# A change to a kernel

A Trainium2 kernel in Tile for eight cores. Each change is traced through the code before it is run; then its result is given, and at the end why.

## The inputs

From the reference program:

~~~python
kernel_name = 'mk_conv_preact_d2_conv_nchw384_d61436'
def setup_float32(seed: int = 0):
    np.random.seed(seed)
    _w = jnp.asarray
    def _rec_inputs():
        import jax
        import jax.numpy as jnp
        _gk = jax.random.key(0)
        x = -0.0003483 + 1 * jax.random.normal(jax.random.fold_in(_gk, 1), (1, 384, 192, 192), jnp.float32)
        return x
    x = _rec_inputs()
    def _L0_conv_setup():
        import jax, jax.numpy as jnp
        import numpy as np
        from jax import lax
        DIM = 384
        HEADS = 8
        DS = 2
        def _topk_softmax(attn, kk):
            idx = lax.top_k(attn, kk)[1]
            mask = jax.nn.one_hot(idx, attn.shape[-1], dtype=attn.dtype).sum(-2)
            return jax.nn.softmax(jnp.where(mask > 0, attn, -jnp.inf), axis=-1)
        key = jax.random.key(0)
        ks = jax.random.split(key, 6)
        d = DIM
        x = jax.random.normal(ks[0], (1, d, 192, 192), jnp.float32)
        w_qkv = jax.random.normal(ks[1], (3 * d, d), jnp.float32) * 0.02
        b_qkv = jnp.zeros((3 * d,), jnp.float32)
        w_dw = jax.random.normal(ks[2], (3 * d, 1, 3, 3), jnp.float32) * 0.1
        b_dw = jnp.zeros((3 * d,), jnp.float32)
        w_proj = jax.random.normal(ks[3], (d, d), jnp.float32) * 0.02
        b_proj = jnp.zeros((d,), jnp.float32)
        temperature = jnp.ones((HEADS, 1, 1), jnp.float32)
        a1 = jnp.array([0.2], jnp.float32)
        a2 = jnp.array([0.2], jnp.float32)
        a3 = jnp.array([0.2], jnp.float32)
        a4 = jnp.array([0.2], jnp.float32)
        return {'x': x, 'w_qkv': w_qkv, 'b_qkv': b_qkv, 'w_dw': w_dw, 'b_dw': b_dw, 'w_proj': w_proj, 'b_proj': b_proj, 'temperature': temperature, 'a1': a1, 'a2': a2, 'a3': a3, 'a4': a4}
    _L0_conv_all = _L0_conv_setup()
    _L0_conv_in = {k: v for k, v in _L0_conv_all.items() if k in ('w_qkv', 'b_qkv', 'w_dw', 'b_dw', 'w_proj', 'b_proj', 'temperature', 'a1', 'a2', 'a3', 'a4', )}
    del _L0_conv_all
    def _L1_conv_setup():
        import jax, jax.numpy as jnp
        import numpy as np
        STRIDE = 1
        PAD = 3
        def _dwconv(x, w, stride, pad):
            C = x.shape[1]
            return jax.lax.conv_general_dilated(x, w, window_strides=(stride, stride), padding=[(pad, pad), (pad, pad)], dimension_numbers=('NCHW', 'OIHW', 'NCHW'), feature_group_count=C)
        key = jax.random.key(0)
        k1, k2 = jax.random.split(key)
        x = jax.random.normal(k1, (16, 384, 64, 64), dtype=jnp.float32)
        k_sz = 7
        fan_out = 1 * k_sz * k_sz
        std = np.sqrt(2.0 / fan_out).astype(np.float32)
        weight = jax.random.normal(k2, (384, 1, k_sz, k_sz), dtype=jnp.float32) * std
        return {'x': x, 'weight': weight}
    _L1_conv_all = _L1_conv_setup()
    _L1_conv_in = {k: v for k, v in _L1_conv_all.items() if k in ('weight', )}
    del _L1_conv_all
    return {
        "x": x,
        "L0_conv_w_qkv": _L0_conv_in["w_qkv"],
        "L0_conv_b_qkv": _L0_conv_in["b_qkv"],
        "L0_conv_w_dw": _L0_conv_in["w_dw"],
        "L0_conv_b_dw": _L0_conv_in["b_dw"],
        "L0_conv_w_proj": _L0_conv_in["w_proj"],
        "L0_conv_b_proj": _L0_conv_in["b_proj"],
        "L0_conv_temperature": _L0_conv_in["temperature"],
        "L0_conv_a1": _L0_conv_in["a1"],
        "L0_conv_a2": _L0_conv_in["a2"],
        "L0_conv_a3": _L0_conv_in["a3"],
        "L0_conv_a4": _L0_conv_in["a4"],
        "L1_conv_weight": _L1_conv_in["weight"],
    }
def setup_inputs():
    return {k: jnp.asarray(v).astype(jnp.bfloat16) for k, v in setup_float32(0).items()}
~~~

## The kernel

This version passes the check below. Parts that the changes do not touch are left out, as marked.

~~~python
import numpy as np
import ml_dtypes
import concourse.bass as bass
from concourse import mybir
from concourse.libnrt import ArmIdentity, get_dma_mask_from_physical
from concourse.kernels.custom_comms.mesh import tile_mesh_allgather_device, tile_mesh_alltoall_device
BF = mybir.dt.bfloat16
F32 = mybir.dt.float32
ALU = mybir.AluOpType
ACTF = mybir.ActivationFunctionType
AX = mybir.AxisListType
GROUPS = [list(range(8))]
NPX = 12 * 192 * 192
KS = (24, 32, 36, 38)
SEGS = ((0, 1, 2), (2, 3, 4, 5), (5, 6, 7))
BLKS = ((0, 1, 2), (1, 2, 3, 4), (3, 4, 5))
SOFF = (0, 3, 7)
BOFF = (0, 192, 448)
def input_shard_spec():
    return {"L1_conv_weight": (("core_a", "core_b", "hbm"), None, None, None)}
class Pack:
    def __init__(self):
        self.parts, self.n = {}, 0
    def add(self, name, a):
        a = np.asarray(a, np.float64)
        p, shape = a.shape[0], a.shape[1:]
        w = int(np.prod(shape))
        self.parts[name] = (p, shape, self.n, a.reshape(p, w))
        self.n += w
    def array(self, dt):
        out = np.zeros((128, self.n))
        for p, _, o, a in self.parts.values():
            out[:p, o:o + a.shape[1]] = a
        return np.ascontiguousarray(out).astype(dt)
    def view(self, tile, name):
        p, shape, o, a = self.parts[name]
        v = tile[0:p, o:o + a.shape[1]]
        if len(shape) == 2:
            v = v.rearrange("p (a b) -> p a b", a=shape[0])
        return v
def kernel(tc, ins, outs):
    nc = tc.nc
    pid = nc.partition_id()
    x = ins["x"][:, :, :, :].rearrange("o c h w -> (o c) h w")
    xk = x.rearrange("(k p) h w -> p k h w", p=128)
    ch = np.arange(384)
    ind = np.zeros((128, 3, 32)); indT = np.zeros((32, 3, 128))
    ind[ch % 128, ch // 128, ch // 12] = 1
    indT[ch // 12, ch // 128, ch % 128] = 1
    perm = np.zeros((49, 49))
    idx = np.arange(49).reshape(7, 7)
    for k in range(4):
        for o_, i_ in zip(idx.ravel(), np.rot90(idx, k).ravel()):
            perm[i_, o_] += 0.25
    segm = np.zeros((128, 10)); oh48 = np.zeros((128, 3, 48)); same = np.zeros((128, 7, 128)); hsel = np.zeros((8, 3, 128))
    pairs = [(a, t) for t in range(3) for a in range(3) if set(SEGS[a]) & set(SEGS[t])]
    for t in range(3):
        for p in range(128):
            c = 128 * t + p
            segm[p, SOFF[t] + SEGS[t].index(c // 48)] = 1
            oh48[p, t, c % 48] = 1
            hsel[c // 48, t, p] = 1
    for i, (a, t) in enumerate(pairs):
        same[:, i, :] = ((128 * a + np.arange(128))[:, None] // 48) == ((128 * t + np.arange(128))[None, :] // 48)
    hmask = np.ones((104, 2)); hmask[0:4, 0] = 0; hmask[100:104, 1] = 0
    upw = np.zeros((96, 192)); upw[np.arange(192) // 2, np.arange(192)] = 1
# ... lines 67 to 79 stand in the diff
    Ad = nc.dram_tensor("Ad", [48, AW], BF)
    Td = nc.dram_tensor("Td", [104, 48, 728], BF)
    NCH = 8
    CC = 48 // NCH
    Od = nc.dram_tensor("Od", [48, 192, 192], BF)
    Ld = nc.dram_tensor("Ld", [8, 48, 192 * 192], BF)
    const = tc.sbuf_pool(name="const", bufs=1)
    cp = const.__enter__()
    s1c = tc.sbuf_pool(name="s1", bufs=1)
    s1 = s1c.__enter__()
    ET = mybir.EngineType
    msc = tc.manual_schedule(engines={ET.PE, ET.DVE, ET.Activation, ET.Pool, ET.SP})
    msc.__enter__()
    cb = cp.tile([128, CB.n], BF, name="cb")
    cf = cp.tile([128, CF.n], F32, name="cf")
    ce = s1.tile([128, CE.n], F32, name="ce", tag="pool")
# ... lines 96 to 101 stand in the diff
    b_d = cp.tile([128, 18], BF, name="b_d")
    dw = cp.tile([128, 9, 9], BF, name="dw")
    b_pj = cp.tile([1, 384], BF, name="b_pj")
    tmp8 = cp.tile([8, 1], BF, name="tmp8")
    a_b = cp.tile([128, 4], BF, name="a_b")
    wq = ins["L0_conv_w_qkv"][:, :].rearrange("(t p) c -> p t c", p=128)
    with nc.allow_non_contiguous_dma(reason="small"):
        nc.scalar.dma_start(out=cb[:], in_=t_cb[:, :])
# ... lines 110 to 133 stand in the diff
    nc.vector.memset(ones32[:], 1.0)
    nc.vector.memset(onesb[:], 1.0)
    nc.vector.memset(mhalf[:], -0.5)
    psp_c = tc.psum_pool(name="psp", bufs=2)
    psp = psp_c.__enter__()
    def bankA(dt=F32):
        return psp.tile([128, 2, 512] if dt == F32 else [128, 2, 1024], dt, name="pa", tag="pa")
    def bankB(dt=F32):
        return psp.tile([128, 2, 512] if dt == F32 else [128, 2, 1024], dt, name="pb", tag="pb")
    dg = cp.tile([128, 81, 64], BF, name="dg")
    nc.gpsimd.tensor_tensor(out=dg[:], in0=ey64.unsqueeze(1).broadcast_to([128, 81, 64]),
                            in1=dw[:].rearrange("p t f -> p (t f)").unsqueeze(2).broadcast_to([128, 81, 64]), op=ALU.mult)
    pt = bankB(BF)
    nc.tensor.transpose(pt[0:49, 0, 0:48], w7[:], ey[0:48, 0:48])
    w7T = cp.tile([49, 48], BF, name="w7T")
    nc.vector.tensor_copy(out=w7T[:], in_=pt[0:49, 0, 0:48])
    p7 = bankB()
    nc.tensor.matmul(p7[0:48, 0, 0:49], w7T[:], perm_t, start=True, stop=True)
    Asb = s1.tile([48, 207, 7], BF, name="Asb", tag="xsT")
    nc.vector.memset(Asb[:], 0.0)
    for d in range(7):
        nc.vector.tensor_copy(out=Asb[:, 103 + 3 - d, :], in_=p7[0:48, 0, 7 * d:7 * d + 7])
    nc.sync.dma_start(out=Ad[:, :], in_=Asb[:].rearrange("c u d -> c (u d)"))
    Adh = Ad[:, :].tensor
    xc = xs_[:, :, 2:26, :].rearrange("p k h w -> p k (h w)")
    ps1 = bankA()
    n = 0
    for k in range(3):
        for i in range(36):
            nc.tensor.matmul(ps1[:, 0, 0:32], xc[:, k, 128 * i:128 * i + 128], indb[:, k, :], start=(n == 0), stop=(n == 107))
            n += 1
    sq = cp.tile([128, 3, 2], F32, name="sq")
    junk = cp.tile([128, 4608], BF, name="junk", tag="Z")
    for k in range(3):
        nc.scalar.activation(out=junk[:, 0:2688], in_=xc[:, k, 0:2688], func=ACTF.Square, accum_out=sq[:, k, 0:1])
        nc.vector.scalar_tensor_tensor(out=junk[:, 2688:4608], in0=xc[:, k, 2688:4608], scalar=1.0, in1=xc[:, k, 2688:4608],
                                       op0=ALU.mult, op1=ALU.mult, accum_out=sq[:, k, 1:2])
    sm1 = cp.tile([128, 32], F32, name="sm1")
    nc.vector.tensor_copy(out=sm1[:], in_=ps1[:, 0, 0:32])
    pst = bankB()
    nc.tensor.matmul(pst[0:32, 0, 0:1], sm1[:], ones32[:], start=True, stop=True)
    for k in range(3):
        nc.tensor.matmul(pst[0:32, 0, 2:4], ind32[:, k, :], sq[:, k, :], start=(k == 0), stop=(k == 2))
    st1 = cp.tile([32, 2], F32, name="st1")
    nc.vector.tensor_copy(out=st1[:, 0:1], in_=pst[0:32, 0, 0:1])
    nc.vector.tensor_reduce(out=st1[:, 1:2], in_=pst[0:32, 0, 2:4], axis=AX.X, op=ALU.add)
    st1g = cp.tile([32, 8, 2], F32, name="st1g")
    tile_mesh_allgather_device(tc, st1g[:], st1[:], "R p f -> S p R f", replica_groups=GROUPS)
    wT = cp.tile([128, 3, 1152], BF, name="wT")
    for k in range(3):
        pt = bankB(BF)
        for t in range(9):
            nc.tensor.transpose(pt[:, t // 8, 128 * (t % 8):128 * (t % 8) + 128], wqkv_n[:, t, 128 * k:128 * k + 128], ey)
        nc.scalar.copy(out=wT[:, k, 0:1024], in_=pt[:, 0, :])
        nc.scalar.copy(out=wT[:, k, 1024:1152], in_=pt[:, 1, 0:128])
    xs2v = s1.tile([128, 3, 12, 192], BF, name="xs2v", tag="qT")
    xs2 = cp.tile([128, 3, 12, 96], BF, name="xs2", tag="Z")
    nc.vector.tensor_tensor(out=xs2v[:], in0=xs_[:, :, 2:26:2, :], in1=xs_[:, :, 3:26:2, :], op=ALU.add)
    def mean_rstd(sums, npart, ng, name):
        mr = cp.tile([npart, 2, ng], F32, name=name)
        m2 = cp.tile([npart, 2, ng], F32, name=name + "t")
        nc.vector.tensor_scalar(out=m2[:], in0=sums, scalar1=1.0 / NPX, scalar2=None, op0=ALU.mult)
        nc.vector.tensor_copy(out=mr[:, 0], in_=m2[:, 0])
        nc.vector.tensor_tensor(out=m2[:, 0], in0=m2[:, 0], in1=m2[:, 0], op=ALU.mult)
        nc.vector.scalar_tensor_tensor(out=m2[:, 1], in0=m2[:, 1], scalar=1e-5, in1=m2[:, 0], op0=ALU.add, op1=ALU.subtract)
# ... lines 199 to 239 stand in the diff
    nc.gpsimd.memset(xr[0:4, :, 0, 4:196], 0.0)
    nc.gpsimd.memset(xr[96:104, :, 1, 4:196], 0.0)
# ... lines 242 to 249 stand in the diff
    for q in range(8):
        cs = slice(6 * q, 6 * q + 6)
        nc.sync.dma_start(out=xr[4:104, cs, 0, 4:196], in_=xh[0:100, bass.ds(pid * 48 + 6 * q, 6), :])
        nc.sync.dma_start(out=xr[0:100, cs, 1, 4:196], in_=xh[92:192, bass.ds(pid * 48 + 6 * q, 6), :])
    load_T(T1, 0)
    qkp = s1.tile([128, 6, 14, 98], BF, name="qkp", tag="pool")
    evc = tc.sbuf_pool(name="ev", bufs=2)
    evp = evc.__enter__()
    def pads(tt):
        nc.vector.memset(tt[:, :, :, 0:1], 0.0)
# ... lines 260 to 266 stand in the diff
                    rr = 4 * u + 2 * i
                    nc.tensor.matmul(pq[:, i, 0:384], wT[:, k, 128 * t:128 * t + 128], xs_[:, k, rr:rr + 2, :].rearrange("p h w -> p (h w)"),
                                     start=(k == 0), stop=(k == 2))
            ev = evp.tile([128, 2, 2, 192], BF, name="ev")
            nc.scalar.activation(out=ev[:].rearrange("p a b w -> p a (b w)"), in_=pq[:, :, 0:384], func=ACTF.Identity, bias=bias[:, t:t + 1])
            vm = evp.tile([128, 2, 192], BF, name="vm")
            nc.vector.tensor_tensor(out=vm[:], in0=ev[:, :, 0, :], in1=ev[:, :, 1, :], op=ALU.max)
            nc.vector.tensor_tensor(out=dst[:, 2 * u:2 * u + 2, 1:97], in0=vm[:, :, 0::2], in1=vm[:, :, 1::2], op=ALU.max)
            if hook:
                hook()
# ... lines 277 to 295 stand in the diff
        for t in range(3):
            c0 = 384 * k + 128 * t
            nc.tensor.transpose(pt[:, c0 // 1024, c0 % 1024:c0 % 1024 + 128], wp_n[:, t, 128 * k:128 * k + 128], ey)
# ... lines 299 to 305 stand in the diff
        for r in range(4):
            for k in range(3):
                c0 = 512 * (r % 2) + 128 * k
# ... lines 309 to 315 stand in the diff
    def flip(t):
        pt = bankA(BF)
        for i in range(2):
            for u in range(6):
                nc.tensor.transpose(pt[0:96, i, 128 * u:128 * u + 128], qk_h[:, 2 * t + i, 96 * u:96 * u + 96], ey)
# ... lines 321 to 353 stand in the diff
    nc.vector.memset(bdA[:], 0.0)
    def softmax():
        def bc(ap, n):
            return ap.unsqueeze(2).broadcast_to([128, 3, n])
        smx = s1.tile([128, 1300], F32, name="smx", tag="qT")
        so_ = [0]
        def small(a, b=None):
            w = a * (b or 1)
            v = smx[:, so_[0]:so_[0] + w]
            so_[0] += w
            return v.rearrange("p (a b) -> p a b", a=a) if b else v
        S = small(150)
        nc.vector.tensor_reduce(out=S[:], in_=payg[:].rearrange("p r f -> p f r"), axis=AX.X, op=ALU.add)
        yield
        nc.vector.tensor_scalar(out=S[:, 144:150], in0=S[:, 144:150], scalar1=1e-24, scalar2=None, op0=ALU.max)
# ... lines 369 to 377 stand in the diff
            pl = [(i, a) for i, (a, tt) in enumerate(pairs) if tt == t]
            for n, (i, a) in enumerate(pl):
                nc.tensor.matmul(prk[:, 0, 48 * t:48 * t + 48], same_t[:, i, :], dk[:, a, :], start=(n == 0), stop=(n == len(pl) - 1))
        nc.vector.tensor_tensor(out=rn[:, 0], in0=rn[:, 0], in1=tmp_c[:], op=ALU.mult)
        yield
        L = small(3, 48)
        nc.vector.tensor_tensor(out=L[:], in0=S[:, 0:144].rearrange("p (j f) -> p j f", j=3), in1=bc(rn[:, 0], 48), op=ALU.mult)
        yield
        nc.vector.tensor_tensor(out=L[:], in0=L[:], in1=prk[:, 0, 0:144].rearrange("p (j f) -> p j f", j=3), op=ALU.mult)
        yield
        srt = small(3, 40)
        wk = small(3, 48)
        for it in range(5):
            for j in range(3):
                src = L[:, j] if it == 0 else wk[:, j]
                nc.vector.max(out=srt[:, j, 8 * it:8 * it + 8], in_=src)
                yield
                if it < 4:
                    nc.vector.match_replace(out=wk[:, j], in_to_replace=srt[:, j, 8 * it:8 * it + 8], in_values=src, imm_value=-1e30)
                    yield
        mx = srt[:, :, 0:1]
        sE = small(3, 38)
        nc.vector.tensor_tensor(out=sE[:], in0=srt[:, :, 0:38], in1=mx.broadcast_to([128, 3, 38]), op=ALU.subtract)
        yield
        nc.scalar.activation(out=sE[:], in_=sE[:], func=ACTF.Exp)
        yield
        E = small(3, 48)
        nc.vector.tensor_tensor(out=E[:], in0=L[:], in1=mx.broadcast_to([128, 3, 48]), op=ALU.subtract)
        yield
        nc.scalar.activation(out=E[:], in_=E[:], func=ACTF.Exp)
        yield
        Z = small(4, 3)
        lo = 0
        for i, kk in enumerate(KS):
            nc.vector.tensor_reduce(out=Z[:, i], in_=sE[:, :, lo:kk], axis=AX.X, op=ALU.add)
            yield
            if i:
                nc.vector.tensor_tensor(out=Z[:, i], in0=Z[:, i], in1=Z[:, i - 1], op=ALU.add)
                yield
            lo = kk
        nc.vector.reciprocal(out=Z[:], in_=Z[:])
        yield
        nc.vector.tensor_tensor(out=Z[:], in0=Z[:], in1=a_b[:].unsqueeze(2).broadcast_to([128, 4, 3]), op=ALU.mult)
        yield
        acc = small(3, 48)
        mk = small(3, 48)
        for i, kk in enumerate(KS):
            d_ = acc if i == 0 else mk
            nc.vector.tensor_tensor(out=d_[:], in0=L[:], in1=srt[:, :, kk - 1:kk].broadcast_to([128, 3, 48]), op=ALU.is_ge)
            yield
            nc.vector.tensor_tensor(out=d_[:], in0=d_[:], in1=bc(Z[:, i], 48), op=ALU.mult)
            yield
            if i:
                nc.vector.tensor_tensor(out=acc[:], in0=acc[:], in1=mk[:], op=ALU.add)
                yield
        nc.vector.tensor_tensor(out=acc[:], in0=acc[:], in1=E[:], op=ALU.mult)
        yield
        for t in range(3):
            ns = len(SEGS[t])
            o0 = BOFF[t] + 48 * SEGS[t][0] - 64 * BLKS[t][0]
            nc.vector.tensor_tensor(out=bdA[:, o0:o0 + 48 * ns].rearrange("p (s d) -> p s d", d=48), in0=acc[:, t].unsqueeze(1).broadcast_to([128, ns, 48]),
                                    in1=segm_t[:, SOFF[t]:SOFF[t] + ns].unsqueeze(2).broadcast_to([128, ns, 48]), op=ALU.mult)
            yield
# ... lines 441 to 451 stand in the diff
    vd = cp.tile([128, 6, 576], BF, name="vd", tag="Z")
    for t in range(3):
        dw_tile(6 + t, vp[:, t], vd, 2 * t)
        hook(8)
    load_T(T2, 1)
    for _ in smg:
        pass
    AT = s1.tile([128, 10, 128], BF, name="AT", tag="gda")
    bdp = s1.tile([128, 10, 2, 64], BF, name="bdp", tag="sgb")
    nc.vector.tensor_copy(out=bdp[:], in_=bdA[:].rearrange("p (b c) -> p b c", c=64).unsqueeze(2).broadcast_to([128, 10, 2, 64]))
    pt = bankB(BF)
    for i in range(10):
        nc.tensor.transpose(pt[:, i // 7, 128 * (i % 7):128 * (i % 7) + 128], bdp[:, i].rearrange("p a c -> p (a c)"), ey)
    nc.vector.tensor_copy(out=AT[:, 0:7].rearrange("p b c -> p (b c)"), in_=pt[:, 0, 0:896])
    nc.scalar.copy(out=AT[:, 7:10].rearrange("p b c -> p (b c)"), in_=pt[:, 1, 0:384])
    g = s1.tile([128, 3, 2, 576], BF, name="g", tag="pool")
    PT = s1.tile([96, 8, 12, 48], BF, name="PT", tag="qT")
    tP = xsT
    psm = psp.tile([128, 2, 512], F32, name="pa", tag="pa")
    for q in range(2):
        for t in range(3):
            ps = bankB()
            nb = len(BLKS[t])
            for bi, B in enumerate(BLKS[t]):
                for j in range(2):
                    nc.tensor.matmul(ps[:, j, 0:288], AT[64 * j:64 * j + 64, BOFF[t] // 64 + bi, :], vd[64 * j:64 * j + 64, B, 288 * q:288 * q + 288],
                                     start=(bi == 0), stop=(bi == nb - 1))
            nc.scalar.activation(out=g[:, t, :, 288 * q:288 * q + 288], in_=ps[:, :, 0:288], func=ACTF.Gelu)
    n = 0
    for q in range(2):
        for j in range(2):
            for i in range(3):
                r = 6 * j + 3 * q + i
                if n % 2 == 0:
                    ps = bankB()
                o_ = ps[0:96, n % 2, 0:384]
                nc.tensor.matmul(o_, onesb[0:1, 0:96], b_pj[:], start=True, stop=False)
                for t in range(3):
                    nc.tensor.matmul(o_, g[:, t, j, 96 * (3 * q + i):96 * (3 * q + i) + 96], wpT[:, t, :], start=False, stop=(t == 2))
                nc.scalar.copy(out=PT[:, :, r, :], in_=o_.rearrange("p (s c) -> p s c", s=8))
                n += 1
            rs = slice(6 * j + 3 * q, 6 * j + 3 * q + 3)
            nc.vector.tensor_tensor(out=tP[:, :, rs], in0=PT[:, :, rs], in1=xsT[:, :, rs], op=ALU.add)
            nc.vector.tensor_tensor(out=tP[:, :, rs], in0=tP[:, :, rs], in1=PT[:, :, rs], op=ALU.mult)
    for r in range(12):
        for f, src in ((0, PT), (1, tP)):
            nc.tensor.matmul(psm[0:104, f, 0:384], onesb[0:96, :], src[:, :, r, :], start=(r == 0), stop=(r == 11))
    p1r = bankB()
    for f in range(2):
        nc.tensor.matmul(p1r[0:104, 0, 32 * f:32 * f + 32], st1[:, f:f + 1].broadcast_to([32, 104]), ey32[0:32, 0:32], start=True, stop=True)
    st1r = cp.tile([104, 2, 32], F32, name="st1r")
    nc.vector.tensor_copy(out=st1r[:].rearrange("p f g -> p (f g)"), in_=p1r[0:104, 0, 0:64])
    st2a = cp.tile([104, 2, 32], F32, name="st2a")
    for f in range(2):
        nc.vector.tensor_reduce(out=st2a[:, f], in_=psm[0:104, f, 0:384].rearrange("p (g c) -> p g c", c=12), axis=AX.X, op=ALU.add)
    st2 = cp.tile([104, 8, 8], F32, name="st2")
    for f in range(2):
        nc.vector.scalar_tensor_tensor(out=st2[:, :, 4 * f:4 * f + 4], in0=st2a[:, f].rearrange("p (s g) -> p s g", g=4), scalar=4.0,
                                       in1=st1r[:, f].rearrange("p (s g) -> p s g", g=4), op0=ALU.mult, op1=ALU.add)
    PTr = cp.tile([96, 100, 48], BF, name="PTr", tag="Z")
    nc.gpsimd.memset(PTr[:, 0:2], 0.0)
    nc.gpsimd.memset(PTr[:, 98:100], 0.0)
    tile_mesh_alltoall_device(tc, PTr[:, 2:98].rearrange("p (r l) c -> p r (l c)", r=8), PT[:].rearrange("p s r c -> p s (r c)"), replica_groups=GROUPS)
    st2g = cp.tile([104, 8, 8], F32, name="st2g")
    tile_mesh_alltoall_device(tc, st2g[:], st2[:], replica_groups=GROUPS)
    s2s = cp.tile([104, 8], F32, name="s2s")
    nc.vector.tensor_reduce(out=s2s[:], in_=st2g[:].rearrange("p r f -> p f r"), axis=AX.X, op=ALU.add)
    mr2 = mean_rstd(s2s[:].rearrange("p (f g) -> p f g", f=2), 104, 4, "mr2")
    nm = cp.tile([104, 2, 4], F32, name="nm")
    for b in range(2):
        nc.vector.tensor_scalar(out=nm[:, b], in0=mr2[:, 0], scalar1=hm[:, b:b + 1], scalar2=None, op0=ALU.mult)
    msc.__exit__(None, None, None)
    psp_c.__exit__(None, None, None)
    evc.__exit__(None, None, None)
    s1c.__exit__(None, None, None)
    psp_c = tc.psum_pool(name="psp2", bufs=2)
    psp = psp_c.__enter__()
    s2c = tc.sbuf_pool(name="s2", bufs=3)
    s2 = s2c.__enter__()
    odv = Od[:, :, :].rearrange("c (b p) w -> b p c w", b=2)
    ov = outs[0][:, :, :, :].rearrange("o c h w -> (o c) (h w)")
    ovr = outs[0][:, :, :, :].rearrange("o c (b p) w -> b p (o c) w", b=2)
    def arms(engine):
        for arm in tc.SwitchCoreId([engine], n=128):
            r = arm.logical % 8
            tgt = next(a for a in (ArmIdentity(k, n=128) for k in range(128)) if a.logical == arm.logical - r)
            yield arm, r, tgt
    with tc.collective(replica_groups=GROUPS, shared_outs=[Ld[:, :, :]], sems=NCH) as cc:
        for q in range(NCH):
            c0 = CC * q
            PD = s2.tile([96, 100, 2, CC], BF, name="PD")
            (nc.vector.tensor_copy if q == 0 else nc.scalar.copy)(out=PD[:], in_=PTr[:, :, c0:c0 + CC].unsqueeze(2).broadcast_to([96, 100, 2, CC]))
            PDf = PD[:].rearrange("p l d c -> p (l d) c")
            for (a, z) in ((c0, c0 + 4), (c0 + 4, c0 + 6)) if (c0 % 12) == 0 else ((c0, c0 + 2), (c0 + 2, c0 + 6)):
                gq = a // 12
                for b in range(2):
                    pu = bankA()
                    for c in range(a, z):
                        lr0 = 48 * b
                        nc.tensor.matmul(pu[0:104, (c - a) // 2, 192 * ((c - a) % 2):192 * ((c - a) % 2) + 192],
                                         PDf[:, 2 * lr0:2 * lr0 + 104, c - c0], upw_t, start=True, stop=True)
                    nb = (z - a) // 2
                    xv = xr[:, a:z, b, 4:196].rearrange("p (n e) w -> p n e w", e=2)
                    nc.vector.scalar_tensor_tensor(out=xv, in0=xv, scalar=nm[:, b, gq:gq + 1], in1=pu[0:104, 0:nb, 0:384].rearrange("p n (e w) -> p n e w", e=2),
                                                   op0=ALU.subtract, op1=ALU.add)
            o = s2.tile([104, CC, 2, 192], BF, name="o")
            for c in range(c0, c0 + CC):
# ... lines 559 to 562 left out
                for dj in range(7):
                    nc.tensor.matmul(pv, T[:, c % 24, :, dj], xr[:, c, :, 1 + dj:193 + dj], start=(dj == 0), stop=(dj == 6))
                tt = s2.tile([104, 2, 192], BF, name="tt")
                nc.scalar.activation(out=tt[:], in_=pv, func=ACTF.Identity, bias=mr2[:, 0, gq:gq + 1], scale=mr2[:, 1, gq:gq + 1])
                nc.vector.tensor_tensor(out=o[:, c - c0], in0=tt[:], in1=xr[:, c, :, 4:196], op=ALU.add)
            for arm, r, tgt in arms(mybir.EngineType.SP):
                for b in range(2):
                    if r:
                        nc.sync.dma_start(out=odv[b][:, c0:c0 + CC, :], in_=o[4:100, :, b, :])
                    else:
                        nc.sync.dma_start(out=ovr[b][:, c0:c0 + CC, :], in_=o[4:100, :, b, :])
            for arm, r, tgt in arms(mybir.EngineType.Pool):
                if r:
                    mask = get_dma_mask_from_physical(int(arm) % 128, int(tgt) % 128)
                    src = Od[c0:c0 + CC, :, :].rearrange("c h w -> c (h w)")
                    cc.remote_dma(Ld[r, c0:c0 + CC, :], src, remote_sem=cc.sems[q], pid=tgt.pa.pnc, routing_id=tgt.pa.rid, dma_engine_mask=mask)
                else:
                    if q == 0:
                        cc.wait_entry_barrier(synchronizes=[Ld[:, :, :]])
                    cc.wait_inc(cc.sems[q], 80, acquire=[Ld[1:8, c0:c0 + CC, :]])
            for arm, r, tgt in arms(mybir.EngineType.SP):
                if r == 0:
                    nc.sync.dma_start(out=ov.rearrange("(r c) f -> r c f", r=8)[1:8, c0:c0 + CC], in_=Ld[1:8, c0:c0 + CC, :])
    for z in (s2c, psp_c, const):
        z.__exit__(None, None, None)
~~~

## The check

Each version is built for the chip and then run in the instruction-level simulator with its race detector on. The run must end, and the outputs must be finite and agree with the reference within bounds. A version can fail by a data race, a semaphore race, a deadlock, NaN or inf, wrong values, a read of memory that it has not written, or a refusal by the build. The simulator fills memory that was never written with NaN and refuses most reads of bytes that still belong to an earlier tile. Tile gives a tile its slot at its first write; tiles of one tag take their slots in the order in which the code first writes them, while other ready work may be reordered; a deadlock over slots is found when the kernel is built.

## Change 1, to the kernel above

~~~diff
--- before.py
+++ after.py
@@ -67,13 +67,17 @@
     CB = Pack()
     CB.add("eye", np.eye(128)); CB.add("ind", ind); CB.add("perm", perm); CB.add("upw", upw); CB.add("eye64", np.concatenate([np.eye(64), np.eye(64)]))
     CE = Pack()
-    CE.add("ind", ind); CE.add("indT", indT); CE.add("hsel", hsel)
+    CE.add("ind", ind); CE.add("indT", indT)
     CF = Pack()
     CF.add("segm", segm); CF.add("oh48", oh48)
-    CF.add("hmask", hmask); CF.add("eye", np.eye(128)); CF.add("same", same)
+    fold = np.zeros((128, 2, 128))
+    for i in range(2):
+        fold[np.arange(128), i, 64 * i + np.arange(128) % 64] = 1
+    CF.add("fold", fold); CF.add("hmask", hmask); CF.add("eye", np.eye(32)); CF.add("same", same)
     edge = np.ones((8, 2)); edge[0, 0] = 0; edge[7, 1] = 0
     t_cb = nc.inline_tensor(CB.array(ml_dtypes.bfloat16), name="c_bf")
     t_cf = nc.inline_tensor(CF.array(np.float32), name="c_f32")
+    t_hs = nc.inline_tensor(hsel.reshape(8, 384).astype(np.float32), name="c_hsel")
     t_ce = nc.inline_tensor(CE.array(np.float32), name="c_early")
     t_edge = nc.inline_tensor(edge.astype(np.float32), name="c_edge")
     AW = 207 * 7
@@ -96,6 +100,8 @@
     xs_ = cp.tile([128, 3, 28, 192], BF, name="xs_", tag="xs")
     wqkv_n = s1.tile([128, 9, 384], BF, name="wqkv_n", tag="qT")
     wp_n = s1.tile([128, 3, 384], BF, name="wp_n", tag="gda")
+    hsel_f = s1.tile([8, 384], F32, name="hsel_f", tag="sgb")
+    hsel_t = hsel_f[:].rearrange("h (t p) -> h t p", t=3)
     w7 = cp.tile([48, 49], BF, name="w7")
     edg = cp.tile([128, 2], F32, name="edg")
     b_q = cp.tile([128, 9], BF, name="b_q")
@@ -110,24 +116,27 @@
         nc.scalar.dma_start(out=dw[:], in_=ins["L0_conv_w_dw"][:, :, :, :].rearrange("(t p) a i j -> p t (a i j)", p=128))
         for k in range(3):
             nc.sync.dma_start(out=xs_[:, k, 2:26, :], in_=xk[:, k, bass.ds(pid * 24, 24), :])
+        nc.scalar.dma_start(out=ce[:], in_=t_ce[:, :])
         nc.scalar.dma_start(out=w7[:], in_=ins["L1_conv_weight"][:, :, :, :].rearrange("c a i j -> c (a i j)"))
+        nc.scalar.dma_start(out=b_q[:], in_=ins["L0_conv_b_qkv"][:].rearrange("(t p) -> p t", p=128))
         nc.sync.dma_start(out=wqkv_n[:, 0:9], in_=wq[:, :])
-        nc.scalar.dma_start(out=ce[:], in_=t_ce[:, :])
-        nc.sync.dma_start(out=xs_[:, :, 0:2, :], in_=xk[:, :, bass.ds((pid * 24 + 190) % 192, 2), :])
-        nc.sync.dma_start(out=xs_[:, :, 26:28, :], in_=xk[:, :, bass.ds((pid * 24 + 24) % 192, 2), :])
-        nc.sync.dma_start(out=wp_n[:], in_=ins["L0_conv_w_proj"][:, :].rearrange("(t p) c -> p t c", p=128))
-        nc.gpsimd.dma_start(out=b_q[:], in_=ins["L0_conv_b_qkv"][:].rearrange("(t p) -> p t", p=128))
-        for j in range(2):
-            nc.gpsimd.dma_start(out=b_d[64 * j:64 * j + 64], in_=ins["L0_conv_b_dw"][:].rearrange("(t p) -> p t", p=64))
-        nc.gpsimd.dma_start(out=edg[:], in_=t_edge[:, :][bass.ds(pid, 1), :].broadcast_to([128, 2]))
-        nc.sync.dma_start(out=cf[:], in_=t_cf[:, :])
-        nc.sync.dma_start(out=b_pj[:], in_=ins["L0_conv_b_proj"][:].rearrange("(o c) -> o c", o=1))
-        nc.sync.dma_start(out=tmp8[:], in_=ins["L0_conv_temperature"][:, :, :].rearrange("h a b -> h (a b)"))
-        for i in range(4):
-            nc.sync.dma_start(out=a_b[:, i:i + 1], in_=ins[f"L0_conv_a{i+1}"][:].rearrange("(o a) -> o a", o=1).broadcast_to([128, 1]))
+    def late_loads():
+        with nc.allow_non_contiguous_dma(reason="small"):
+            yield nc.sync.dma_start(out=xs_[:, :, 0:2, :], in_=xk[:, :, bass.ds((pid * 24 + 190) % 192, 2), :])
+            yield nc.sync.dma_start(out=xs_[:, :, 26:28, :], in_=xk[:, :, bass.ds((pid * 24 + 24) % 192, 2), :])
+            yield nc.sync.dma_start(out=edg[:], in_=t_edge[:, :][bass.ds(pid, 1), :].broadcast_to([128, 2]))
+            yield nc.sync.dma_start(out=wp_n[:], in_=ins["L0_conv_w_proj"][:, :].rearrange("(t p) c -> p t c", p=128))
+            for j in range(2):
+                yield nc.sync.dma_start(out=b_d[64 * j:64 * j + 64], in_=ins["L0_conv_b_dw"][:].rearrange("(t p) -> p t", p=64))
+            yield nc.sync.dma_start(out=tmp8[:], in_=ins["L0_conv_temperature"][:, :, :].rearrange("h a b -> h (a b)"))
+            yield nc.sync.dma_start(out=hsel_f[:], in_=t_hs[:, :])
+            yield nc.sync.dma_start(out=cf[:], in_=t_cf[:, :])
+            yield nc.sync.dma_start(out=b_pj[:], in_=ins["L0_conv_b_proj"][:].rearrange("(o c) -> o c", o=1))
+            for i in range(4):
+                yield nc.sync.dma_start(out=a_b[:, i:i + 1], in_=ins[f"L0_conv_a{i+1}"][:].rearrange("(o a) -> o a", o=1).broadcast_to([128, 1]))
     ey, indb, perm_t, upw_t, ey64 = (CB.view(cb, n) for n in ("eye", "ind", "perm", "upw", "eye64"))
-    ind32, indTt, hsel_t = (CE.view(ce, n) for n in ("ind", "indT", "hsel"))
-    segm_t, oh_t, hm, ey32, same_t = (CF.view(cf, n) for n in ("segm", "oh48", "hmask", "eye", "same"))
+    ind32, indTt = (CE.view(ce, n) for n in ("ind", "indT"))
+    segm_t, oh_t, hm, ey32, same_t, fold_t = (CF.view(cf, n) for n in ("segm", "oh48", "hmask", "eye", "same", "fold"))
     ones32 = cp.tile([128, 1], F32, name="ones32")
     onesb = cp.tile([128, 104], BF, name="onesb")
     mhalf = cp.tile([128, 8], F32, name="mhalf")
@@ -199,41 +208,35 @@
         nc.gpsimd.tensor_tensor(out=mr[:, 1], in0=m2[:, 1], in1=mhalf[0:npart, 0:ng], op=ALU.pow)
         return mr
     s1s = cp.tile([32, 2], F32, name="s1s")
-    nc.vector.tensor_reduce(out=s1s[:], in_=st1g[:].rearrange("p r f -> p f r"), axis=AX.X, op=ALU.add)
+    ag1_done = nc.vector.tensor_reduce(out=s1s[:], in_=st1g[:].rearrange("p r f -> p f r"), axis=AX.X, op=ALU.add)
     mr1 = mean_rstd(s1s[:].unsqueeze(2), 32, 1, "mr1")
     pch = bankB()
+    late = late_loads()
+    first_late = next(late)
+    tc.add_manual_dep(first_late.ins, ag1_done.ins.name, mybir.DependencyInfo(mybir.DependencyClass.Sync, mybir.DependencyReason.DATA), reason="later loads behind the first exchange")
+    for _ in late:
+        pass
     for k in range(3):
         nc.tensor.matmul(pch[:, 0, 2 * k:2 * k + 2], indTt[:, k, :], mr1[:].rearrange("p f o -> p (f o)"), start=True, stop=True)
     chn = cp.tile([128, 3, 2], F32, name="chn")
-    ag1_done = nc.vector.tensor_copy(out=chn[:].rearrange("p k f -> p (k f)"), in_=pch[:, 0, 0:6])
-    for (a, z) in ((0, 128), (128, 1152)):
+    nc.vector.tensor_copy(out=chn[:].rearrange("p k f -> p (k f)"), in_=pch[:, 0, 0:6])
+    mhl = cp.tile([128, 3, 2], BF, name="mhl")
+    bias = cp.tile([128, 9], F32, name="bias")
+    def scale_w(a, z):
         for k in range(3):
             nc.vector.tensor_scalar(out=wT[:, k, a:z], in0=wT[:, k, a:z], scalar1=chn[:, k, 1:2], scalar2=None, op0=ALU.mult)
-    mhl = cp.tile([128, 3, 2], BF, name="mhl")
+    def mk_bias(a, z):
+        pbi = bankB()
+        for t in range(a, z):
+            for k in range(3):
+                nc.tensor.matmul(pbi[:, 0, 2 * t:2 * t + 2], wT[:, k, 128 * t:128 * t + 128], mhl[:, k, :], start=(k == 0), stop=(k == 2))
+        nc.vector.tensor_reduce(out=bias[:, a:z], in_=pbi[:, 0, 2 * a:2 * z].rearrange("p (t f) -> p t f", f=2), axis=AX.X, op=ALU.add)
+        nc.vector.tensor_tensor(out=bias[:, a:z], in0=b_q[:, a:z], in1=bias[:, a:z], op=ALU.subtract)
+    scale_w(0, 128)
     nc.vector.tensor_copy(out=mhl[:, :, 0], in_=chn[:, :, 0])
     nc.vector.tensor_tensor(out=mhl[:, :, 1], in0=chn[:, :, 0], in1=mhl[:, :, 0], op=ALU.subtract)
-    pbi = bankB()
-    for t in range(9):
-        for k in range(3):
-            nc.tensor.matmul(pbi[:, 0, 2 * t:2 * t + 2], wT[:, k, 128 * t:128 * t + 128], mhl[:, k, :], start=(k == 0), stop=(k == 2))
-    bias = cp.tile([128, 9], F32, name="bias")
-    nc.vector.tensor_reduce(out=bias[:], in_=pbi[:, 0, 0:18].rearrange("p (t f) -> p t f", f=2), axis=AX.X, op=ALU.add)
-    nc.vector.tensor_tensor(out=bias[:], in0=b_q[:], in1=bias[:], op=ALU.subtract)
-    ptp = bankB()
-    tm8 = cp.tile([8, 1], F32, name="tm8")
-    nc.vector.tensor_copy(out=tm8[:], in_=tmp8[:])
-    for t in range(3):
-        nc.tensor.matmul(ptp[:, 0, t:t + 1], hsel_t[:, t, :], tm8[:], start=True, stop=True)
-    tmp_c = cp.tile([128, 3], F32, name="tmp_c")
-    nc.vector.tensor_copy(out=tmp_c[:], in_=ptp[:, 0, 0:3])
-    bd32 = cp.tile([128, 18], F32, name="bd32")
-    nc.vector.tensor_copy(out=bd32[:], in_=b_d[:])
+    mk_bias(0, 1)
     xh = x.rearrange("c h w -> h c w")
-    first_bg = [True]
-    def gate(d):
-        if first_bg[0]:
-            tc.add_manual_dep(d.ins, ag1_done.ins.name, mybir.DependencyInfo(mybir.DependencyClass.Sync, mybir.DependencyReason.DATA), reason="background loads after the first exchange")
-            first_bg[0] = False
     xr = cp.tile([104, 48, 2, 200], BF, name="xr")
     nc.gpsimd.memset(xr[:, :, :, 0:4], 0.0)
     nc.gpsimd.memset(xr[:, :, :, 196:200], 0.0)
@@ -242,8 +245,7 @@
     T1 = cp.tile([104, 24, 104, 7], BF, name="T1")
     for q in range(16):
         src = bass.AP(Adh, 3 * q * AW + 103 * 7, [[AW, 3], [-7, 104], [1, 728]])
-        d = nc.sync.dma_start(out=Td[:, 3 * q:3 * q + 3, :].rearrange("p c f -> c p f"), in_=src)
-        gate(d)
+        nc.sync.dma_start(out=Td[:, 3 * q:3 * q + 3, :].rearrange("p c f -> c p f"), in_=src)
     def load_T(T, half):
         for q in range(4):
             nc.sync.dma_start(out=T[:, 6 * q:6 * q + 6].rearrange("p c m d -> p c (m d)"), in_=Td[:, 24 * half + 6 * q:24 * half + 6 * q + 6, :])
@@ -260,7 +262,7 @@
         nc.vector.memset(tt[:, :, :, 97:98], 0.0)
     pads(qkp)
     def qkv_tile(t, dst, hook=None):
-        for u in range(7):
+        for u in (1, 2, 3, 4, 5, 0, 6):
             pq = bankA()
             for k in range(3):
                 for i in range(2):
@@ -277,19 +279,38 @@
         nc.vector.tensor_scalar(out=dst[:, 0, 1:97], in0=dst[:, 0, 1:97], scalar1=edg[:, 0:1], scalar2=None, op0=ALU.mult)
         nc.vector.tensor_scalar(out=dst[:, 13, 1:97], in0=dst[:, 13, 1:97], scalar1=edg[:, 1:2], scalar2=None, op0=ALU.mult)
     def dw_tile(t, src, out, o0):
-        ps = [bankB(), bankB()]
-        for tap in range(9):
-            di, dj = tap // 3, tap % 3
-            for q in range(2):
+        for q in range(2):
+            ps = bankB()
+            for tap in range(9):
+                di, dj = tap // 3, tap % 3
                 for i in range(2):
                     for j in range(2):
                         r0 = 6 * j + 3 * q + di
-                        nc.tensor.matmul(ps[i][64 * j:64 * j + 64, q, 0:288], dg[64 * i:64 * i + 64, 9 * t + tap, :],
+                        nc.tensor.matmul(ps[64 * j:64 * j + 64, i, 0:288], dg[64 * i:64 * i + 64, 9 * t + tap, :],
                                          src[64 * i:64 * i + 64, r0:r0 + 3, dj:dj + 96], start=(tap == 0), stop=(tap == 8))
-        for i in range(2):
-            nc.scalar.activation(out=out[:, o0 + i].rearrange("p (q f) -> p q f", q=2), in_=ps[i][:, :, 0:288], func=ACTF.Identity,
-                                 bias=bd32[:, 2 * t + i:2 * t + i + 1])
-    qkv_tile(0, qkp[:, 0])
+            fs = slice(288 * q, 288 * q + 288)
+            nc.scalar.activation(out=out[:, o0, fs], in_=ps[:, 0, 0:288], func=ACTF.Identity, bias=bd32[:, 2 * t:2 * t + 1])
+            nc.vector.tensor_scalar(out=out[:, o0 + 1, fs], in0=ps[:, 1, 0:288], scalar1=bd32[:, 2 * t + 1:2 * t + 2], scalar2=None, op0=ALU.add)
+    n0 = [0]
+    def first_tile():
+        n0[0] += 1
+        if n0[0] == 1:
+            scale_w(128, 1152)
+            mk_bias(1, 9)
+        elif n0[0] >= 5:
+            k = n0[0] - 5
+            nc.vector.tensor_tensor(out=xs2[:, k], in0=xs2v[:, k, :, 0::2], in1=xs2v[:, k, :, 1::2], op=ALU.add)
+    qkv_tile(0, qkp[:, 0], first_tile)
+    qkv_tile(1, qkp[:, 1])
+    ptp = bankB()
+    tm8 = cp.tile([8, 1], F32, name="tm8")
+    nc.vector.tensor_copy(out=tm8[:], in_=tmp8[:])
+    for t in range(3):
+        nc.tensor.matmul(ptp[:, 0, t:t + 1], hsel_t[:, t, :], tm8[:], start=True, stop=True)
+    tmp_c = cp.tile([128, 3], F32, name="tmp_c")
+    nc.vector.tensor_copy(out=tmp_c[:], in_=ptp[:, 0, 0:3])
+    bd32 = cp.tile([128, 18], F32, name="bd32")
+    nc.vector.tensor_copy(out=bd32[:], in_=b_d[:])
     wpT = cp.tile([128, 3, 384], BF, name="wpT")
     pt = bankB(BF)
     for k in range(3):
@@ -299,7 +320,7 @@
     wpf = wpT[:].rearrange("p k o -> p (k o)")
     nc.vector.tensor_copy(out=wpf[:, 0:1024], in_=pt[:, 0, :])
     nc.vector.tensor_copy(out=wpf[:, 1024:1152], in_=pt[:, 1, 0:128])
-    nc.vector.tensor_tensor(out=xs2[:], in0=xs2v[:, :, :, 0::2], in1=xs2v[:, :, :, 1::2], op=ALU.add)
+    qkv_tile(2, qkp[:, 2])
     xsT = s1.tile([96, 8, 12, 48], BF, name="xsT", tag="xsT")
     for r0 in range(0, 12, 4):
         pt = bankA(BF)
@@ -309,7 +330,7 @@
                 nc.tensor.transpose(pt[0:96, r // 2, c0:c0 + 128], xs2[:, k, r0 + r, :], ey)
         for r in range(4):
             nc.scalar.mul(out=xsT[:, :, r0 + r, :], in_=pt[0:96, r // 2, 512 * (r % 2):512 * (r % 2) + 384].rearrange("p (s c) -> p s c", s=8), mul=0.5)
-    for t in range(1, 6):
+    for t in range(3, 6):
         qkv_tile(t, qkp[:, t])
     qk_h = cp.tile([128, 12, 576], BF, name="qk_h", tag="Z")
     qkT = s1.tile([96, 6, 2, 768], BF, name="qkT", tag="qT")
@@ -321,33 +342,35 @@
             o_ = qkT[:, :, :, 128 * t + 64 * i:128 * t + 64 * i + 64]
             i_ = pt[0:96, i, 0:768].rearrange("p (u j c) -> p u j c", j=2, c=64)
             (nc.vector.tensor_copy if i == 0 else nc.scalar.copy)(out=o_, in_=i_)
+    ssq = s1.tile([128, 2, 6], F32, name="ssq")
+    jsq = s1.tile([128, 2, 576], BF, name="jsq", tag="gda")
+    def squares(t):
+        nc.scalar.activation(out=jsq[:, 0], in_=qk_h[:, 2 * t], func=ACTF.Square, accum_out=ssq[:, 0, t:t + 1])
+        nc.vector.scalar_tensor_tensor(out=jsq[:, 1], in0=qk_h[:, 2 * t + 1], scalar=1.0, in1=qk_h[:, 2 * t + 1], op0=ALU.mult, op1=ALU.mult,
+                                       accum_out=ssq[:, 1, t:t + 1])
     for t in range(6):
         dw_tile(t, qkp[:, t], qk_h, 2 * t)
         if t:
             flip(t - 1)
+            squares(t - 1)
     flip(5)
+    squares(5)
     qf = qkT[:].rearrange("p u j c -> p (u j) c")
-    psS, psG = bankB(), bankB()
+    psS, psN = bankB(), bankB()
     so = 0
     for t in range(3):
         k0, kn = 384 + 48 * SEGS[t][0], 48 * len(SEGS[t])
         for n in range(12):
             nc.tensor.matmul(psS[:, 0, so:so + kn], qf[:, n, 128 * t:128 * t + 128], qf[:, n, k0:k0 + kn], start=(n == 0), stop=(n == 11))
         so += kn
-    for a in range(2):
-        for t in range(3):
-            c0 = 384 * a + 128 * t
-            for n in range(12):
-                nc.tensor.matmul(psG[:, a, 128 * t:128 * t + 128], qf[:, n, c0:c0 + 128], qf[:, n, c0:c0 + 128], start=(n == 0), stop=(n == 11))
+    for i in range(2):
+        nc.tensor.matmul(psN[:, 0, 0:6], fold_t[:, i, :], ssq[:, i, :], start=(i == 0), stop=(i == 1))
     pay = s1.tile([128, 150], F32, name="pay")
     sg = s1.tile([128, 10, 48], F32, name="sg", tag="sgb")
     nc.vector.tensor_tensor(out=sg[:], in0=psS[:, 0, 0:480].rearrange("p (s d) -> p s d", d=48), in1=segm_t.unsqueeze(2).broadcast_to([128, 10, 48]), op=ALU.mult)
     for t in range(3):
         nc.vector.tensor_reduce(out=pay[:, 48 * t:48 * t + 48], in_=sg[:, SOFF[t]:SOFF[t] + len(SEGS[t])].rearrange("p s d -> p d s"), axis=AX.X, op=ALU.add)
-    gd = s1.tile([128, 2, 3, 128], F32, name="gd", tag="gda")
-    for a in range(2):
-        nc.vector.tensor_tensor(out=gd[:, a], in0=psG[:, a, 0:384].rearrange("p (t c) -> p t c", t=3), in1=ey32.unsqueeze(1).broadcast_to([128, 3, 128]), op=ALU.mult)
-    nc.vector.tensor_reduce(out=pay[:, 144:150], in_=gd[:].rearrange("p a t c -> p (a t) c"), axis=AX.X, op=ALU.add)
+    nc.vector.tensor_copy(out=pay[:, 144:150], in_=psN[:, 0, 0:6])
     payg = s1.tile([128, 8, 150], F32, name="payg")
     tile_mesh_allgather_device(tc, payg[:], pay[:], "R p f -> S p R f", replica_groups=GROUPS)
     bdA = s1.tile([128, 640], BF, name="bdA")
@@ -369,9 +392,12 @@
         yield
         rn = small(2, 3)
         nc.gpsimd.tensor_tensor(out=rn[:].rearrange("p a j -> p (a j)"), in0=S[:, 144:150], in1=mhalf[:, 0:6], op=ALU.pow)
-        yield
+        for _ in range(6):
+            yield
         dk = small(3, 48)
         nc.vector.tensor_tensor(out=dk[:], in0=oh_t, in1=bc(rn[:, 1], 48), op=ALU.mult)
+        yield
+        yield
         yield
         prk = bankB()
         for t in range(3):
@@ -441,11 +467,13 @@
     vp = s1.tile([128, 3, 14, 98], BF, name="vp", tag="pool")
     pads(vp)
     smg = softmax()
+    nu = [0]
     def hook(n=4):
-        for _ in range(n):
-            next(smg, None)
-    qkv_tile(6, vp[:, 0])
-    hook(7)
+        nu[0] += 1
+        if nu[0] > 3:
+            for _ in range(n):
+                next(smg, None)
+    qkv_tile(6, vp[:, 0], hook)
     for t in (1, 2):
         qkv_tile(6 + t, vp[:, t], hook)
     T2 = cp.tile([104, 24, 104, 7], BF, name="T2", tag="xs")
~~~

### Trace

1. The hunks in order.
- Constants: `hsel` leaves `ce` and becomes DRAM `t_hs` [8,384]; `cf` gains `fold` (256 columns), and its `eye` shrinks to 32.
- `hsel_f`, tag "sgb", is new in `s1`.
- Loads: `ce` and `b_q` go early on the ACT queue; the rest go to `late_loads()` on SP.
- Statistics: `ag1_done` becomes the reduce of `st1g`; wT scaling and bias split into `scale_w`/`mk_bias` (tag "pb").
- Td: `gate` removed.
- `qkv_tile`: u order 1..5,0,6.
- `dw_tile`: one bankB per q, bank index i; DVE evacuates i=1.
- `first_tile` hook scales, makes biases and writes `xs2` (tag "Z"); `ptp`, `tm8`, `bd32` move later.
- Norms: `ssq`, `jsq` (tag "gda"), `psN` replace `psG`, `gd`.
- Softmax: more yields; `hook` skips three calls.

2. Late loads. `first_late` waits on `ag1_done`. Does anything before that reduce need a late tensor? DVE, ACT, PE, Pool and SP are on a manual schedule. Earlier readers are: `dg` (cb, dw), the `w7` transpose, `p7` (`perm_t` from cb), `ps1` (cb, xs_ rows 2:26) and `sq` (xs_ rows 2:26), `pst` (`ind32` from `ce`), `wT` (`wqkv_n`, cb) and `xs2v` (rows 2:26). All of those loads stay in the early block. `mean_rstd` uses `mhalf`, a memset. No cycle.

3. First readers of late tensors. The halo rows are read at u=0 and u=6 of tile 0; `edg` is read at the end of `qkv_tile`; `wp_n` in the transposes into `wpT`; `b_d`, `tmp8`, `hsel_f` at `ptp`/`bd32`; `cf` from `segm_t`, `fold_t` on; `a_b` in the softmax; `b_pj` in the matmul with `onesb`. Every one follows `for _ in late: pass`. The generator holds `allow_non_contiguous_dma` open across its yields until it is exhausted, and only `add_manual_dep` stands between. SP issues plain copies with equal dtypes, so leaving the Pool queue loses no cast or accumulate.

4. Removed gate. Could Td reads pass the write of Ad? The old gate ordered only after `chn`, not after the Ad DMA; the Ad write and the `Adh` read name the same DRAM tensor, the same kind of tracked dependency that `load_T` on Td uses. The gate was never what ordered them.

5. Split of wT and bias. `scale_w(0,128)`, then `mk_bias(0,1)` fills columns 0:2 and `bias[:,0:1]`. Tile 0 at u=1 reads wT columns 0:128 and `bias[:,0:1]`. After that trip n0=1: `scale_w(128,1152)`, `mk_bias(1,9)` writes `pbi[:,0,2:18]`, reduced as [128,8,2] into `bias[:,1:9]`. Columns are scaled once each: 128+1024=1152. Each t group runs k=0..2 to its end before the next `start` clears the bank's bits, so finished sums only lose bits. Tile 1 comes after, with its bias made.

6. u order. u=1 reads xs_ rows 4..7 and writes dst 2,3; u=0 reads 0..3 and writes 0,1; u=6 reads 24..27 and writes 12,13. All 14 rows are written before the edge multiplications.

7. `xs2`. Is each k written once? There are seven hook calls; n0=5,6,7 gives k=0,1,2, shapes [128,12,96] on both sides. `junk`, the earlier "Z" tile, is finished by then; `xs2` is read by the `xsT` transposes, after `qkv_tile(2)` and before `dw_tile(0)` first writes `qk_h`. `xs2v` ends at n0=7, before `qkT` takes "qT".

8. Other tags. "gda": `wp_n` last read for `wpT`, then `jsq`, then `AT`. "sgb": `hsel_f` last read at `ptp`, then `sg`, then `bdp`. "pool": `ce` ends with the `indTt` matmuls, before `pads(qkp)`; the later `hsel_t` read no longer touches `ce`, which closes what would have been a slot cycle. "xsT": Asb ends with its DMA to Ad.

9. `dw_tile` banks. The Trainium skill's PSUM page says that two row tiles may not write one bank × quadrant together. Here row tile i writes `ps[..., i, 0:288]`, and a [128,2,512] F32 tile is two banks, so i=0 and i=1 are apart. Within a bank j=0 covers partitions 0-63 and j=1 64-127: each start clears its own two quadrants. Nine taps accumulate per (i,j). Trip q=1 takes the other pb slot; the next call's q=0 reuses the first after both evacuations. ACT reads bank 0, DVE bank 1: no collision. `fs` is 0:288 then 288:576, filling both outputs. Matmul operands [64,64] and [64,3,96] are unchanged.

10. Norms. `qk_h[:, 2t+i]` holds partition 64j+c. `squares(t)` fills `ssq[:,0,t]` on ACT and `ssq[:,1,t]` on DVE, t=0..4 in the loop and 5 after it: all 12 columns. `fold[p,i,64i+p%64]=1`, so psN[64i+c,t] sums j=0,1 for channel 128t+64i+c; the i=0 matmul leaves zeros on rows 64-127 and the i=1 matmul adds. Column t=3a+tt matches the old `c0 = 384*a+128*t` order. `accum_out` is F32 and the form equals that of `sq`. The copy to `pay[:,144:150]` is [128,6] on both sides.

11. `ey32` is now [32,32]. Its remaining printed reader is `ey32[0:32, 0:32]`; the `gd` product, which needed 128, is gone. Lines 559-562 are left out.

12. `ptp`: `hsel_t` [8,3,128] against `tm8` [8,1], three single-matmul groups in distinct columns. `bd32` precedes `dw_tile(0)`; `tmp_c` precedes softmax.

13. Softmax hooks. The first three calls do nothing, then 18 calls of 4 steps before the first V `dw_tile`. `prk` is written and read out within about the first 20 steps, while only bankA is in use, so its slot is free when `dw_tile` asks. The tail `for _ in smg` exhausts it before `bdA` is read.

14. Space. `const`: large tiles xs 34944, T1 34944, xr 38400, Z 13824, dg 10368, wT 6912, cf 5360, wpT 2304, cb 1058; the small ones about 3000; together about 151100. `s1`: 16464+18432+2560+9216+2560+600+4800+1280+48=55960. `ev`: 2×2304=4608. The sum is about 211700, and rounding to 32 bytes gives about 212200 against about 212800. Growth is +640 for `cf`, 64 for `ssq`, −512 for "gda" (3072 to 2560): +192. Any SBUF staging inside the exchange helpers is not printed; on the printed tiles it fits, with under 1 KiB to spare.

15. Weighing. No step produced a fault. The riskiest new access is the two-row-tile write in `dw_tile`, closed by `ps[64 * j:64 * j + 64, i, 0:288]` putting each row tile in its own bank; the space margin is the next doubt. The forecast is a pass.

Verdict before the run: it passes the check (chance of passing: 86 in 100).

### Result

The version passed the check.

## Why change 1 passed

A near version deadlocked:

~~~text
concourse.bass_interp.DeadlockException: Deadlock detected!
Tile qkp_417 (needed by I-421, InstMemset from kernel.py::257) is waiting for a slot of tag 'pool' of pool 's1' (bufs=1); all of that tag's slots are held by ce_111.
Tile T2_2009 (needed by I-2245, InstDMACopy from kernel.py::247) is waiting for a slot of tag 'xs' of pool 'const' (bufs=1); all of that tag's slots are held by xs__112.
If the tiles on a line above must be live at the same time, raise bufs= for their tag or give some of them another tag.
Core 0, ins I-422, InstMemset from kernel.py::258 deadlocked waiting for instruction I-421, InstMemset from kernel.py::257 to start in instruction I-422
[cut]
~~~

From that version to this one:

~~~diff
--- before.py
+++ after.py
@@ -68,5 +68,5 @@
     CB.add("eye", np.eye(128)); CB.add("ind", ind); CB.add("perm", perm); CB.add("upw", upw); CB.add("eye64", np.concatenate([np.eye(64), np.eye(64)]))
     CE = Pack()
-    CE.add("ind", ind); CE.add("indT", indT); CE.add("hsel", hsel)
+    CE.add("ind", ind); CE.add("indT", indT)
     CF = Pack()
     CF.add("segm", segm); CF.add("oh48", oh48)
@@ -74,8 +74,9 @@
     for i in range(2):
         fold[np.arange(128), i, 64 * i + np.arange(128) % 64] = 1
-    CF.add("fold", fold); CF.add("hmask", hmask); CF.add("eye", np.eye(128)); CF.add("same", same)
+    CF.add("fold", fold); CF.add("hmask", hmask); CF.add("eye", np.eye(32)); CF.add("same", same)
     edge = np.ones((8, 2)); edge[0, 0] = 0; edge[7, 1] = 0
     t_cb = nc.inline_tensor(CB.array(ml_dtypes.bfloat16), name="c_bf")
     t_cf = nc.inline_tensor(CF.array(np.float32), name="c_f32")
+    t_hs = nc.inline_tensor(hsel.reshape(8, 384).astype(np.float32), name="c_hsel")
     t_ce = nc.inline_tensor(CE.array(np.float32), name="c_early")
     t_edge = nc.inline_tensor(edge.astype(np.float32), name="c_edge")
@@ -100,4 +101,6 @@
     wqkv_n = s1.tile([128, 9, 384], BF, name="wqkv_n", tag="qT")
     wp_n = s1.tile([128, 3, 384], BF, name="wp_n", tag="gda")
+    hsel_f = s1.tile([8, 384], F32, name="hsel_f", tag="sgb")
+    hsel_t = hsel_f[:].rearrange("h (t p) -> h t p", t=3)
     w7 = cp.tile([48, 49], BF, name="w7")
     edg = cp.tile([128, 2], F32, name="edg")
@@ -127,4 +130,5 @@
                 yield nc.sync.dma_start(out=b_d[64 * j:64 * j + 64], in_=ins["L0_conv_b_dw"][:].rearrange("(t p) -> p t", p=64))
             yield nc.sync.dma_start(out=tmp8[:], in_=ins["L0_conv_temperature"][:, :, :].rearrange("h a b -> h (a b)"))
+            yield nc.sync.dma_start(out=hsel_f[:], in_=t_hs[:, :])
             yield nc.sync.dma_start(out=cf[:], in_=t_cf[:, :])
             yield nc.sync.dma_start(out=b_pj[:], in_=ins["L0_conv_b_proj"][:].rearrange("(o c) -> o c", o=1))
@@ -132,5 +136,5 @@
                 yield nc.sync.dma_start(out=a_b[:, i:i + 1], in_=ins[f"L0_conv_a{i+1}"][:].rearrange("(o a) -> o a", o=1).broadcast_to([128, 1]))
     ey, indb, perm_t, upw_t, ey64 = (CB.view(cb, n) for n in ("eye", "ind", "perm", "upw", "eye64"))
-    ind32, indTt, hsel_t = (CE.view(ce, n) for n in ("ind", "indT", "hsel"))
+    ind32, indTt = (CE.view(ce, n) for n in ("ind", "indT"))
     segm_t, oh_t, hm, ey32, same_t, fold_t = (CF.view(cf, n) for n in ("segm", "oh48", "hmask", "eye", "same", "fold"))
     ones32 = cp.tile([128, 1], F32, name="ones32")
~~~

The rule comes from the section on the check and the message: a tile gets its slot at its first write, and with `bufs=1` it waits until the earlier tile of its tag is released. `ce` and `qkp` share tag "pool", so the first write of `qkp`, the memset in `pads(qkp)`, needs every reader of `ce` to be done.

This change moves the `hsel_t` matmuls behind `qkv_tile(0, ...)` and `qkv_tile(1, ...)`, both of which write `qkp`. `CE.add("ind", ind); CE.add("indT", indT)` keeps that safe: `ce` is last read by the `indTt` matmuls, and `hsel` sits in `hsel_f` under tag "sgb", whose next tile `sg` comes long after.

In the near version `hsel` was still in `ce`. The memset I-421 then waited for a matmul that follows it; its operand `tm8` is copied on DVE behind that memset. The message names the pair: `qkp_417` waits for 'pool', held by `ce_111`. The `T2_2009` line is likely a consequence, since the readers of `xs_` are stuck behind the same memset.

In the kernel before the change, the same `hsel_t` matmuls stood before `pads(qkp)`, so `ce` was free in time.

The trace in hindsight. Step 8 decided it: "the later `hsel_t` read no longer touches `ce`, which closes what would have been a slot cycle". That is exactly the near version's deadlock. Step 15 names the row-tile write and the space margin as the main doubts and leaves this slot out of its ranking. Recounted: `cf` 1340 columns, 5360 bytes; `s1` 55960; `ev` 4608; 18 active hook calls; `prk` done by the 14th yield. Step 14 rested on unseen helper staging, and step 11 on left-out lines; the pass settles both for the build and the simulator. The bank placement of step 9 follows from the index `i` in the code; no run on a chip is shown.

To carry over. When a constant's use is moved later, check which tile holds it and whether the next tile of that tag is first written before the new place of use; with one buffer, and where the manual schedule keeps that read or something it needs behind that write on one engine, that read and that write wait on each other.
